# A change to a kernel

A Trainium2 kernel in raw Bass. Each change is traced through the code before it is run; then its result is given, and at the end why.

## The inputs

From the reference program:

~~~python
kernel_name = 'mk_adj_preln_d4_adj_256_8db07b'
~~~

The reference program's inputs, by name, type and shape:

~~~text
x: float32 [128, 64, 256]
adj: float32 [64, 64]
L0_gnn_Wg0: float32 [256, 256]
L0_gnn_bg0: float32 [256]
L0_gnn_Wg1: float32 [256, 256]
L0_gnn_bg1: float32 [256]
L0_gnn_Wih: float32 [4, 1024, 256]
L0_gnn_Whh: float32 [4, 1024, 256]
L0_gnn_bih: float32 [4, 1024]
L0_gnn_bhh: float32 [4, 1024]
L1_gnn_W_lin: float32 [256, 256]
L1_gnn_W_val: float32 [256, 256]
L1_gnn_a: float32 [4, 64]
L1_gnn_W_out: float32 [256, 256]
L1_gnn_src: int32 [512]
L1_gnn_dst: int32 [512]
L2_gnn_W1: float32 [512, 256]
L2_gnn_b1: float32 [512]
L2_gnn_g1: float32 [512]
L2_gnn_be1: float32 [512]
L2_gnn_W2: float32 [256, 512]
L2_gnn_b2: float32 [256]
L2_gnn_g2: float32 [256]
L2_gnn_be2: float32 [256]
L3_gnn_W: float32 [256, 256]
L3_gnn_a: float32 [512, 1]
~~~

## The kernel

This version passes the check below. Parts that the changes do not touch are left out, as marked.

~~~python
from contextlib import ExitStack
import concourse.bass as bass
from concourse import mybir
F32 = mybir.dt.float32
F32R = mybir.dt.float32r
I32 = mybir.dt.int32
ALU = mybir.AluOpType
ACT = mybir.ActivationFunctionType
AX = mybir.AxisListType
P = 128
BATCH, NODES, D = 128, 64, 256
ROWS = BATCH * NODES
KD = D // P
TILE_GRAPHS = P // NODES
GT = 4
GROWS = GT * P
NG = ROWS // GROWS
# ... lines 18 to 23 left out
KH = HID2 // P
# ... lines 25 to 30 left out
NX = 4
# ... lines 32 to 77 left out
class Late:
    ROWS_AT, CONSTS_AT, RANK_AT = 212864, 212352, 208256
    def __init__(self, core, a):
# ... lines 81 to 107 left out
        self.stored = []
class Tables:
    BYTES = 22016
    def __init__(self, core, at, late):
# ... lines 112 to 157 left out
        for g in range(TILE_GRAPHS):
            r = slice(g * NODES, (g + 1) * NODES)
# ... lines 160 to 166 left out
    def __init__(self, eng, sem, n=0):
        self.eng, self.sem, self.n = eng, sem, n
# ... lines 169 to 172 left out
def gcn_phase(core, x, w, bg, adj_t, HT, wih, lstm_first):
    nc = core.nc
    NB = 4
    NI = NG // NB
    STAGES = 4
    with ExitStack() as ctx:
# ... lines 179 to 183 left out
        HI0, LO0, HI1 = (slice(i * P // 4, i * P // 4 + 1) for i in range(3))
# ... lines 185 to 209 left out
        out_done = core.sem("a_out")
# ... lines 211 to 221 left out
        with nc.Block() as block:
            @block.sync
            def _(sp):
                sp.dma_start(xt[0], x[0]).then_inc(x_in[0], 16)
                sp.wait_ge(zeroed, 1)
                for g in range(TILE_GRAPHS):
                    r = slice(g * NODES, (g + 1) * NODES)
# ... lines 229 to 255 left out
            def _(dve):
# ... lines 257 to 263 left out
                def moment(it, b):
# ... lines 265 to 271 left out
                    V.tensor_tensor(ve[b][:, :], ve[b][:, :], mv[b][:, :, 1], ALU.add).then_inc(var_eps, 1)
                def normalise(it, b):
                    dve.wait_ge(rstd_ready, n(it, b))
                    for j in range(GT):
                        last = V.tensor_scalar(xt[b][:, j, :], xt[b][:, j, :], mv[b][:, j, 0:1],
                                               rstd[b][:, j:j + 1], ALU.subtract, ALU.mult)
# ... lines 278 to 285 left out
                def row_sums():
                    lo_rows = slice(P // 4, P // 2)
# ... lines 288 to 312 left out
                def body(it):
                    more = not (isinstance(it, int) and it == NI - 1)
                    for s in range(1, STAGES - 1):
                        for b in range(NB):
# ... lines 317 to 322 left out
                            if not more and s == 2:
                                cols = slice(b * D, (b + 1) * D)
# ... lines 325 to 330 left out
            def _(act):
# ... lines 332 to 335 left out
                def body(it):
# ... lines 337 to 349 left out
                    for b in range(NB):
                        act.wait_ge(mm_done, mm(it, STAGES - 1, b))
                        nc.scalar.activation(HTg[:, :, NB * it + b, :], pV[b], ACT.Relu).then_inc(out_done, 1)
# ... lines 353 to 356 left out
            def _(pe):
# ... lines 358 to 365 left out
                def neighbours(it, s, b, rows):
                    pe.wait_ge(hi_done, half(it, s, b))
                    for k in range(KD):
                        c = slice(k * P, (k + 1) * P)
# ... lines 370 to 373 left out
                def body(it):
                    for b in range(NB):
                        wait(pe, out_done, n(it, b) - NB)
# ... lines 377 to 381 left out
                    for b in range(NB):
                        halves_ready(it, 1, b)
                        for f in range(KD):
                            c = slice(f * P, (f + 1) * P)
# ... lines 386 to 390 left out
                    for b in range(NB):
                        halves_ready(it, 2, b)
                        for j in range(GT):
                            c = slice(j * P, (j + 1) * P)
# ... lines 395 to 405 left out
def lstm_phase(core, wih, whh, bih, bhh, HT, first, spill, spilled, x, tables, late):
    nc = core.nc
    NC4 = 4 * D
    I, F, G, O = range(4)
    SIG = {I: ACT.Sigmoid, F: ACT.Sigmoid, G: ACT.Tanh, O: ACT.Sigmoid}
    with ExitStack() as ctx:
# ... lines 412 to 480 left out
        with nc.Block() as block:
            @block.sync
            def _(sp):
# ... lines 484 to 497 left out
                for i in range(SPILLS):
                    if i == 2:
                        sp.wait_ge(gate_mm, end.gate(1, end.p - 1, 0, 1) + 4)
                        sp.wait_ge(spilled[0], 16)
                        for b in range(2):
                            part = slice(b * GROWS, (b + 1) * GROWS)
# ... lines 504 to 506 left out
                    part = slice(i * rows, (i + 1) * rows)
                    sp.dma_start(spill[:, :, part], HT[:, :, part]).then_inc(spilled[min(i, 1)], 16)
            @block.tensor
            def _(pe):
                for plan in plans:
                    slot = plan.p % 2
                    wait(pe, w_ready, w_count[plan.p - 1])
                    def body(it, plan=plan, slot=slot):
                        for t in range(plan.p):
                            for b in range(2):
                                for s in range(2):
# ... lines 518 to 527 left out
                                    for g in plan.order(t):
                                        c = slice(g * D + s * P, g * D + s * P + P)
# ... lines 530 to 561 left out
            def _(pool):
                for plan in plans[1:]:
                    def body(it, plan=plan):
                        for t in range(1, plan.p):
                            for b in range(2):
                                for s in range(2):
                                    pool.wait_ge(gate_act, plan.gate(it, t, b, s) + 2)
                                    nc.gpsimd.tensor_tensor(gate[s][:, I, 0:plan.n], gate[s][:, I, 0:plan.n],
                                                            gate[s][:, G, 0:plan.n], ALU.mult).then_inc(ig_ready, 1)
# ... lines 571 to 580 left out
            def _(dve):
                dve.wait_ge(bias_in, 32)
                nc.vector.tensor_tensor(bias[:, :, :], bias[:, :, :], bias2[:, :, :], ALU.add).then_inc(bias_ready, 1)
# ... lines 584 to 602 left out
                def sort_keys():
# ... lines 604 to 607 left out
                    V.scalar_tensor_tensor(out=tables.key_row[:, :], in0=tables.src_row[:, :], scalar=float(EDGES),
                                           in1=tables.iota_row[:, :], op0=ALU.mult, op1=ALU.add)
                    link(V.scalar_tensor_tensor(out=tables.key_col[:, :], in0=tables.src_col[:, :], scalar=float(EDGES),
                                                in1=tables.iota_col[:, :], op0=ALU.mult, op1=ALU.add))
# ... lines 612 to 614 left out
                def count_less(first, end):
                    link(V.tensor_reduce(tables.rank[:, first:end], tables.less[:, first:end, :], AX.X, ALU.add))
# ... lines 617 to 620 left out
                def spread_ends():
# ... lines 622 to 625 left out
                    V.tensor_reduce(tab["strip"][:, :], tab["ident"][:, :].rearrange("p (s c) -> p c s", c=SLOTS)[:, 0:HEADS, :],
                                    AX.X, ALU.add)
                    link(V.memset(tab["sign"][:, :, :], 0.0))
                def degrees():
                    link(V.tensor_tensor(tables.eye2[:, :], tab["ident"][:, 0:NODES], tab["ident"][:, NODES:], ALU.add))
                    V.tensor_tensor(tables.an_t2[:, :], tables.an_t2[:, :], tables.eye2[:, :], ALU.add)
                    link(V.tensor_tensor(tables.an[:, :], tables.adj2[:, :], tables.eye2[:, :], ALU.add))
                    link(V.tensor_tensor(tables.diag[:, :], tables.an[:, :], tables.eye2[:, :], ALU.mult))
                    link(V.tensor_tensor(tables.an[:, :], tables.an[:, :], tables.an_t2[:, :], ALU.add))
                    link(V.tensor_tensor(tables.an[:, :], tables.an[:, :], tables.diag[:, :], ALU.subtract))
                    V.tensor_reduce(tables.deg[:, :], tables.an[:, :], AX.X, ALU.add).then_inc(tables.deg_ready, 1)
                def fold():
                    link(V.scalar_tensor_tensor(out=tables.a_abs[:, :], in0=tables.a_row[:, :], scalar=-1.0, in1=tables.a_row[:, :],
                                                op0=ALU.mult, op1=ALU.max))
                    for k in range(KD):
                        V.scalar_tensor_tensor(out=tables.wq[:, k, :], in0=tables.w_raw[:, 0, k, :], scalar=1.0 - LEAK,
                                               in1=tables.a_abs[:, :], op0=ALU.mult, op1=ALU.mult)
                        last = V.scalar_tensor_tensor(out=tables.prod[:, k, :], in0=tables.w_raw[:, 0, k, :], scalar=LEAK,
                                                      in1=tables.a_row[:, :], op0=ALU.mult, op1=ALU.mult)
                    link(last)
                def signs():
                    V.tensor_reduce(tab["wl"][:, :, 0:HEADS], tables.prod[:, :, :].rearrange("p k (h d) -> p k h d", h=HEADS), AX.X, ALU.add)
# ... lines 648 to 650 left out
                    for k in range(KD):
                        for h in range(2):
                            r, col = slice(h * DH, (h + 1) * DH), SLOTS - 2 + h
# ... lines 654 to 658 left out
                def scale_columns():
                    dve.wait_ge(tables.root_ready, 2)
                    link(V.tensor_scalar(tables.scaled[:, :], tables.eye2[:, :], tables.dcol[:, 0:1], None, ALU.mult))
# ... lines 662 to 690 left out
                for plan in plans:
                    n, T = plan.n, plan.p
                    after = plans[plan.p] if plan.p < SKIPS else None
                    def body(it, end=False, plan=plan, after=after, n=n, T=T):
                        for t in range(T):
                            for b in range(2):
                                for s in range(2):
# ... lines 698 to 710 left out
                                    if t == 0:
                                        dve.wait_ge(gate_act, g0 + 2)
                                        nc.vector.tensor_tensor(c, gate[s][:, I, 0:n], gate[s][:, G, 0:n],
                                                                ALU.mult).then_inc(cell_ready, 1)
                                    else:
                                        dve.wait_ge(gate_act, g0 + 3)
                                        nc.vector.tensor_tensor(c, gate[s][:, F, 0:n], c, ALU.mult).then_inc(fc_ready, 1)
                                        dve.wait_ge(fc_ready, plan.later(it, t, b, s) + 1)
                                        dve.wait_ge(ig_ready, plan.later(it, t, b, s) + 1)
                                        nc.vector.tensor_tensor(c, c, gate[s][:, I, 0:n], ALU.add).then_inc(cell_ready, 1)
                                    dve.wait_ge(gate_act, g0 + ng)
                                    dve.wait_ge(tanh_ready, un + 1)
                                    if t == T - 1:
                                        nc.vector.tensor_tensor(plan.windows(it, b, s, t), plan.flat(gate[s][:, O, :]),
                                                                plan.flat(tc[s][:, :]), ALU.mult).then_inc(h_ready, 1)
                                    else:
                                        nc.vector.tensor_tensor(tc[s][:, 0:n], gate[s][:, O, 0:n], tc[s][:, 0:n],
                                                                ALU.mult).then_inc(h_ready, 1)
# ... lines 729 to 756 left out
def edge_attention(core, x, x2, tables, h_rows, spilled, pairs, late):
# ... lines 758 to 760 left out
    NJ = QT // GT
# ... lines 762 to 765 left out
    with ExitStack() as ctx:
# ... lines 767 to 795 left out
        pTr = pT[:, :, :].rearrange("p k (a d) -> p (k a) d", d=D)
# ... lines 797 to 800 left out
        names = ("half_set t1 x1_done stats var_eps rstd_ready normed t2 h_hi h_lo u_mm s_hi  s_lo "
                 "lin_mm lin_row lin_t lin_done z_mm r_done e_mm soft exp_done at_mm "
                 "at_hi at_lo pairs_made full_mm inverse full_done dst_mm dst_done yT_mm y_hi y_lo o_mm x2_done moved").split()
        sem = {n: core.sem("c_" + n) for n in names}
# ... lines 805 to 811 left out
        total, inv = work[:, 2, 0:NODES], work[:, 2, NODES:2 * NODES]
        halves = (slice(0, NODES), slice(NODES, P))
# ... lines 814 to 817 left out
        with nc.Block() as block:
            @block.sync
            def _(sp):
# ... lines 821 to 835 left out
                def body(q, last=False):
# ... lines 837 to 845 left out
                    if last:
                        sp.wait_ge(sem["t2"], NG)
                        for b in range(2):
                            sp.wait_ge(x1_out[b], 16 * NG // 2)
# ... lines 850 to 872 left out
                for b in range(NR):
                    late.stored.append((x1_moved[b], 32 * NQ * NH // NR))
            @block.gpsimd
            def _(pool):
# ... lines 877 to 879 left out
                def normalise(q, m):
# ... lines 881 to 889 left out
                    nc.gpsimd.tensor_tensor(xn[:, NT:, :], xn[:, NT:, :], rstd[:, NT:].unsqueeze(2).to_broadcast(shape),
                                            ALU.mult).then_inc(sem["normed"], 1)
                def make_pairs(first, end):
                    for n in range(first, end):
                        c, half = n // 2, slice(n % 2 * NODES // 2, (n % 2 + 1) * NODES // 2)
                        shape = [P, NODES // 2, NODES]
                        nc.gpsimd.tensor_tensor(pairs[:, c, :].rearrange("p (i j) -> p i j", j=NODES)[:, half, :],
                                                tab["src"][:, c, half].unsqueeze(2).to_broadcast(shape),
                                                tab["dst"][:, c, :].unsqueeze(1).to_broadcast(shape),
                                                ALU.mult).then_inc(sem["pairs_made"], 1)
# ... lines 900 to 916 left out
            def _(pe):
                def turn_back(q, m):
# ... lines 919 to 922 left out
                    for t in range(GT):
                        for k in range(KD):
                            last = nc.tensor.transpose(pTr[:, t, k * P:(k + 1) * P],
# ... lines 926 to 935 left out
                def linear(q, m):
                    G = NJ * q + m
                    pe.wait_ge(sem["h_hi"], G + 1)
                    pe.wait_ge(sem["h_lo"], G + 1)
# ... lines 940 to 950 left out
                def project(q, m, t):
# ... lines 952 to 954 left out
                    c = slice(t * P, (t + 1) * P)
# ... lines 956 to 964 left out
                        nc.tensor.matmul(pZ[i % 2][:, k, :], keys[:, i, k * P:(k + 1) * P], tab["both"][:, :],
                                         start=True, stop=True).then_inc(sem["z_mm"], 1)
# ... lines 967 to 982 left out
                    nc.tensor.matmul(pE, lin[:, 0:P], f32(tab["both"][:, :]), start=False, stop=True).then_inc(sem["e_mm"], 1)
# ... lines 984 to 988 left out
                def fill(q, n):
# ... lines 990 to 995 left out
                    cols = slice(n * EDGES, (n + 1) * EDGES)
# ... lines 997 to 1027 left out
                def project_out(q, h):
# ... lines 1029 to 1033 left out
                    for t in range(GT // 2):
                        for k in range(KD):
                            c = slice((GT // 2 * k + t) * P, (GT // 2 * k + t + 1) * P)
                            last = mm3(nc, pO[b][:, t * D:(t + 1) * D], yT_hi[b][:, c], yT_lo[b][:, c],
                                       tab["wo_hi"][:, k, :], tab["wo_lo"][:, k, :], k == 0, k == KD - 1)
                    last.then_inc(sem["o_mm"], 1)
# ... lines 1040 to 1142 left out
            def _(act):
# ... lines 1144 to 1189 left out
                def body(q, last=False):
# ... lines 1191 to 1199 left out
                    for h in range(NH):
                        act.wait_ge(sem["yT_mm"], NH * q + h + 1)
                        if h >= 2:
                            act.wait_ge(sem["o_mm"], NH * q + h - 1)
# ... lines 1204 to 1223 left out
            def _(dve):
                V = nc.vector
                def add_x(q, m):
                    G = NJ * q + m
                    dve.wait_ge(sem["t1"], G + 1)
                    V.tensor_tensor(xt[m % 2][:, :, :], pTr, xt[m % 2][:, :, :], ALU.add).then_inc(sem["x1_done"], 1)
# ... lines 1230 to 1237 left out
                def moments(q, m):
# ... lines 1239 to 1246 left out
                    V.tensor_tensor(ve[:, :], ve[:, :], mv[:, :, 1], ALU.add).then_inc(sem["var_eps"], 1)
                def normalise(q, m):
# ... lines 1249 to 1251 left out
                    for t in range(NT):
                        last = V.tensor_scalar(xn[:, t, :], xt[m % 2][:, t, :], mv[:, t, 0:1],
                                               rstd[:, t:t + 1], ALU.subtract, ALU.mult)
                    last.then_inc(sem["normed"], 1)
                def lo_halves(q, m):
                    dve.wait_ge(sem["h_hi"], NJ * q + m + 1)
                    V.scalar_tensor_tensor(out=hT_lo[m % 2][:, :, :], in0=pT[:, :, :], scalar=0.0,
                                           in1=f32(hT_hi[m % 2][:, :, :]), op0=ALU.max, op1=ALU.subtract).then_inc(sem["h_lo"], 1)
                def split_lin(q, m):
# ... lines 1261 to 1268 left out
                    tiles = slice(GT * (m % NJ), GT * (m % NJ) + GT)
                    for i, r in enumerate(halves):
                        last = V.tensor_copy(rows[r, i, :, tiles, :], part[r])
# ... lines 1272 to 1283 left out
                def softmax_step(q, n):
                    w = [work[:, i, :] for i in range(4)]
                    cut = tab["cut"]
                    if n == 0:
                        dve.wait_ge(sem["e_mm"], q + 1)
                        ins = V.tensor_tensor(w[0], pE, tab["log_w"][:, :], ALU.add)
                    if n == 1:
                        ins = V.tensor_tensor_scan(w[1], cut[:, 0:EDGES], w[0], 0.0, ALU.add, ALU.max)
                    if n == 2:
                        ins = V.tensor_tensor_scan(w[2][:, ::-1], cut[:, EDGES:0:-1], w[1][:, ::-1], 0.0, ALU.add, ALU.max)
# ... lines 1294 to 1301 left out
                def share(q, n):
                    rows, nodes = pD[n % (2 * KD)].rearrange("p (i j) -> p i j", j=NODES), slice(n * IF, (n + 1) * IF)
                    at = SOFT * q + 4 + 2 * n
                    dve.wait_ge(sem["full_mm"], NF * q + n + 1)
                    V.tensor_reduce(total[:, nodes], rows, AX.X, ALU.add).then_inc(sem["soft"], 1)
# ... lines 1307 to 1309 left out
                    V.reciprocal(inv[:, nodes], total[:, nodes]).then_inc(sem["inverse"], 1)
                    dve.wait_ge(sem["inverse"], NF * q + n + 1)
                    V.tensor_tensor(full[:, n * EDGES:(n + 1) * EDGES].rearrange("p (i j) -> p i j", j=NODES), rows,
                                    inv[:, nodes].unsqueeze(2).to_broadcast([P, IF, NODES]), ALU.mult).then_inc(sem["full_done"], 1)
# ... lines 1314 to 1347 left out
                def body(q, last=False):
# ... lines 1349 to 1360 left out
                    def add_out(h):
                        dve.wait_ge(sem["o_mm"], NH * q + h + 1)
                        dve.wait_ge(x1_moved[h % NR], 32 * ((NH // NR) * q + h // NR) + 16)
                        part = x1[h % NR][:, :, :].rearrange("p a d -> p (a d)")
                        V.tensor_tensor(part, pO[h % 2], part, ALU.add).then_inc(sem["x2_done"], 1)
                    lo_of_sums(0)
                    for h in range(NH):
                        if h + 1 < NH:
                            lo_of_sums(h + 1)
                        add_out(h)
# ... lines 1371 to 1375 left out
                def edge_rows():
                    V.tensor_tensor(tab["both"][:, :], oh_s, oh_d, ALU.add)
                    dve.wait_ge(tables.products, CHOSEN)
                    V.tensor_tensor(picked, pZ[0][0:NODES, 0, :], oh_d[0:NODES, :], ALU.mult).then_inc(tables.made, 1)
                    V.scalar_tensor_tensor(out=late.hat[:, :], in0=tables.an_t2[:, :], scalar=tables.dcol[:, 0:1],
                                           in1=pE[:, 0:NODES], op0=ALU.mult, op1=ALU.mult).then_inc(tables.made, 1)
# ... lines 1382 to 1384 left out
                    link(V.tensor_scalar(tab["cut"][:, :], tab["cut"][:, :], 1.0, BIG, ALU.subtract, ALU.mult))
                def edge_weight():
                    dve.wait_ge(tables.products, WEIGHED)
                    V.tensor_scalar(weight, pZ[0][:, 1, :], LOG_EPS, None, ALU.add).then_inc(tables.made, 1)
# ... lines 1389 to 1423 left out
def conv_first(core, x2, H1, st1, W2, mhalf, late):
    nc = core.nc
    NI = NG // 2
    with ExitStack() as ctx:
# ... lines 1428 to 1439 left out
        pW = ps("d_pW", [P, KH, GROWS])
        names = ("half_set step w1_ready hat_ready stats var_eps rstd_ready normed "
                 "h_done agg_mm g_hi_done g_lo_done w1_mm h1_done").split()
        sem = {n: core.sem("d_" + n) for n in names}
        H1g = H1.rearrange("p k (g c) -> p k g c", c=GROWS)
        with nc.Block() as block:
            @block.sync
            def _(sp):
                for stored, count in late.stored:
                    sp.wait_ge(stored, count)
# ... lines 1450 to 1455 left out
            def _(pool):
# ... lines 1457 to 1461 left out
                with pool.Fori(0, NG) as g:
                    root(g)
            @block.tensor
            def _(pe):
# ... lines 1466 to 1474 left out
                def aggregate(g, b):
                    pe.wait_ge(sem["h_done"], g + 1)
                    for k in range(KD):
                        c = slice(k * P, (k + 1) * P)
# ... lines 1479 to 1482 left out
                def first(g, b):
                    pe.wait_ge(sem["g_hi_done"], g + 1)
                    pe.wait_ge(sem["g_lo_done"], g + 1)
                    for m in range(KH):
                        wait(pe, sem["h1_done"], KH * (g - 1) + m + 1)
                        c = slice(m * P, (m + 1) * P)
                        for k in range(KD):
                            last = mm3(nc, pW[:, m, :], w1_hi[:, k, c], w1_lo[:, k, c], g_hi[b][:, k, :], g_lo[b][:, k, :],
# ... lines 1491 to 1493 left out
                first(NG - 1, 1)
            @block.scalar
            def _(act):
                act.wait_ge(late.cols_in, 16 * len(late.cols))
                def keep(g, first, end):
                    for m in range(first, end):
                        act.wait_ge(sem["w1_mm"], KH * g + m + 1)
                        nc.scalar.activation(H1g[:, m, g, :], pW[:, m, :], ACT.Identity, bias=b1[:, m:m + 1])\
# ... lines 1502 to 1507 left out
                def body(it):
                    for b in range(2):
# ... lines 1510 to 1514 left out
                        if not (isinstance(g, int) and g == NG - 1):
# ... lines 1516 to 1519 left out
                keep(NG - 1, 0, KH)
            @block.vector
            def _(dve):
                V = nc.vector
                link = Chain(dve, sem["step"])
                def moments(g, b):
# ... lines 1526 to 1536 left out
                    V.tensor_tensor(ve[:, :], ve[:, :], mv[:, :, 1], ALU.add).then_inc(sem["var_eps"], 1)
                def normalise(g, b):
# ... lines 1539 to 1541 left out
                    for t in range(GT):
                        last = V.tensor_scalar(xn[b][:, t, :], xt[b][:, t, :], mv[:, t, 0:1], rstd[:, t:t + 1],
                                               ALU.subtract, ALU.mult)
# ... lines 1545 to 1555 left out
                for g in range(TILE_GRAPHS):
                    r = slice(g * NODES, (g + 1) * NODES)
# ... lines 1558 to 1563 left out
                def body(it):
                    for b in range(2):
                        g = 2 * it + b
                        if not (isinstance(g, int) and g == NG - 1):
# ... lines 1568 to 1574 left out
                        if not (isinstance(g, int) and g >= NG - 2):
                            moments(g + 2, b)
                        if isinstance(g, int) and g == NG - 2:
                            split_w2()
                both_ends(dve, NI, body)
                for g in (NG - 2, NG - 1):
                    for m in range(KH):
                        measure(g, m)
def row_buffers(H1):
    free = H1[:, KD:, :].rearrange("p k (g t d) -> p (k g) t d", t=GT, d=D)
    return ([free[:, at + b] for b in range(n)] for at, n in ((0, NX), (NX, 2), (NX + 2, 2)))
def conv_second(core, a, x2, H1, st1, st2, W2, mhalf, late):
    nc = core.nc
    NI = NG // 2
    with ExitStack() as ctx:
# ... lines 1590 to 1598 left out
        names = "consts cleared folds halves first_relu first_lo step affine_ready relu_done hi_done lo_done o_mm o_done".split()
        sem = {n: core.sem("f_" + n) for n in names}
# ... lines 1601 to 1607 left out
        with nc.Block() as block:
            @block.sync
            def _(sp):
                for t, src in loads:
                    sp.dma_start(t, src).then_inc(sem["consts"], 16)
                sp.wait_ge(sem["relu_done"], NG)
# ... lines 1614 to 1616 left out
            def _(pool):
# ... lines 1618 to 1626 left out
                for i in range(2):
                    wait(pool, sem["folds"], i)
                    nc.gpsimd.tensor_tensor(late.prod[:, :, :], late.w_raw[:, :, :],
                                            late.a_row[:, i, :].unsqueeze(1).to_broadcast([P, KD, D]), ALU.mult).then_inc(sem["cleared"], 1)
# ... lines 1631 to 1633 left out
            def _(dve):
# ... lines 1635 to 1639 left out
                V.tensor_scalar(ve[:, :], mv[:, :, 1], EPS, None, ALU.add).then_inc(late.var_eps, 1)
                dve.wait_ge(late.rstd, 1)
                link(V.tensor_tensor(scale[:, :], g1[:, :], rstd[:, :], ALU.mult))
                link(V.tensor_tensor(moved[:, :], mv[:, :, 0], scale[:, :], ALU.mult))
                V.tensor_tensor(shift[:, :], be1[:, :], moved[:, :], ALU.subtract).then_inc(sem["affine_ready"], 1)
                def split(g, b):
                    dve.wait_ge(sem["relu_done"], g + 1)
                    wait(dve, sem["o_mm"], g - 1)
                    V.tensor_copy(r_hi[b][:, :, :], r[b][:, :, :]).then_inc(sem["hi_done"], 1)
                    dve.wait_ge(sem["hi_done"], g + 1)
                    V.tensor_tensor(r_lo[b][:, :, :], r[b][:, :, :], f32(r_hi[b][:, :, :]), ALU.subtract)\
                        .then_inc(sem["lo_done"], 1)
# ... lines 1652 to 1668 left out
                def fold(i):
                    dve.wait_ge(sem["cleared"], CLEARED + i + 1)
                    V.tensor_reduce(late.wa[:, :, i:i + 1], late.prod[:, :, :], AX.X, ALU.add).then_inc(sem["folds"], 1)
                def last_weights():
                    pair = slice(S1, 2 * S2, S2)
# ... lines 1674 to 1677 left out
                    for h in range(TILE_GRAPHS):
                        rows = slice(h * NODES, (h + 1) * NODES)
                        V.tensor_scalar(late.mask[rows, :, rows], late.adj2[rows, :].unsqueeze(1).to_broadcast([NODES, GT, NODES]),
                                        0.0, MASK, ALU.is_equal, ALU.mult)
                split_first()
                def body(it):
                    for b in range(2):
                        g = 2 * it + b
                        if not (isinstance(g, int) and g == NG - 1):
                            split(g + 1, 1 - b)
                        if isinstance(g, int) and g == NG - 2:
# ... lines 1689 to 1695 left out
                measure(NG - 1)
            @block.scalar
            def _(act):
# ... lines 1699 to 1707 left out
                def keep(g, b):
                    wait(act, sem["o_done"], g)
                    act.wait_ge(sem["o_mm"], g + 1)
# ... lines 1711 to 1716 left out
                def body(it):
                    for b in range(2):
                        g = 2 * it + b
                        if not (isinstance(g, int) and g >= NG - 2):
# ... lines 1721 to 1723 left out
                            act.wait_ge(sem["consts"], 16 * len(loads))
                            nc.scalar.activation(late.w_hi[:, :, :], late.w_raw[:, :, :], ACT.Copy).then_inc(sem["halves"], 1)
                            nc.scalar.activation(late.ident_r[:, :], late.ident[:, :], ACT.Copy)
                both_ends(act, NI, body)
            @block.tensor
            def _(pe):
                def body(it):
                    for b in range(2):
                        g = 2 * it + b
                        first = isinstance(g, int) and g == 0
                        if not first:
                            pe.wait_ge(sem["lo_done"], g + 1)
                        wait(pe, sem["o_done"], g - 1)
                        for m in range(KD):
                            c = slice(m * P, (m + 1) * P)
                            for k in range(KH):
                                if first and m == 0:
                                    if k < KH - 1:
                                        pe.wait_ge(sem["first_lo"], k + 1)
                                    else:
                                        pe.wait_ge(sem["lo_done"], 1)
                                last = mm3(nc, pO[b][:, m, :], W2[0][:, k, c], W2[1][:, k, c], r_hi[b][:, k, :],
                                           r_lo[b][:, k, :], k == 0, k == KH - 1)
                        last.then_inc(sem["o_mm"], 1)
                peeled(pe, NI, body)
def dense_attention(core, x2, out, H1, st2, mhalf, late):
    nc = core.nc
    NI = NG // NX
    with ExitStack() as ctx:
        sb, ps = allocator(nc, ctx)
        ident, ident_r, w_hi, w_lo, wa_hi, wa_lo, mask = (late.ident, late.ident_r, late.w_hi, late.w_lo, late.wa_hi, late.wa_lo,
                                                          late.mask)
        g2, be2, own, other = late.cols["g2"], late.cols["be2"], late.own, late.other
        mv2, ve2, rstd2 = sb("e_mv2", [P, KD, 2]), sb("e_ve2", [P, KD]), sb("e_rstd2", [P, KD])
        scale, shift, moved = sb("e_scale", [P, KD]), sb("e_shift", [P, KD]), sb("e_moved", [P, KD])
        y = sb("e_y", [P, KD, GROWS])
        x3, xt, res = row_buffers(H1)
        xn = sb("e_xn", [P, GT, D])
        st, mv, ve, rstd = sb("e_st", [P, GT, 6]), sb("e_mv", [P, GT, 2]), sb("e_ve", [P, GT]), sb("e_rstd", [P, GT])
        off = sb("e_off", [P, GT])
        hT_hi, hT_lo = ([sb(f"e_hT{n}{b}", [P, KD, GROWS], F32R) for b in range(2)] for n in ("hi", "lo"))
        v = [sb(f"e_v{b}", [P, GT, D]) for b in range(2)]
        e = sb("e_e", [P, GT, NODES])
        top, total, inv = sb("e_top", [P, GT]), sb("e_total", [P, GT]), [sb(f"e_inv{b}", [P, GT]) for b in range(2)]
        prob = sb("e_prob", [P, GT, P])
        probT = sb("e_probT", [P, GT, P])
        pT = ps("e_pT", [P, KD, GROWS])
        pW, pO = ps("e_pW", [P, GT, D]), ps("e_pO", [P, GT, D])
        pS, pP = ps("e_pS", [P, GT, P]), ps("e_pP", [P, GT, P])
# ... lines 1773 to 1779 stand in the diff
        H1g = H1.rearrange("p k (g c) -> p k g c", c=GROWS)
        blocks = [slice(h * NODES, (h + 1) * NODES) for h in range(TILE_GRAPHS)]
        SOFT = 5
        def exists(g):
            return not isinstance(g, int) or 0 <= g < NG
        def steps(eng, step):
            def body(it):
                for b in range(NX):
                    step(NX * it + b, b)
            both_ends(eng, NI, body)
        with nc.Block() as block:
            @block.sync
            def _(sp):
                def step(g, b):
                    if exists(g + 2):
                        sp.wait_ge(sem["x3_done"], g + 1)
                        sp.dma_start(xt[b % 2], x2[g + 2]).then_inc(landed[b % 2], 16)
                    if exists(g - 2):
# ... lines 1798 to 1808 stand in the diff
                nc.gpsimd.tensor_tensor(rstd2[:, :], ve2[:, :], mhalf[:, 0:KD], ALU.pow).then_inc(late.rstd, 1)
                def root(g):
                    pool.wait_ge(sem["var_eps"], g + 1)
                    wait(pool, sem["normed"], g)
                    nc.gpsimd.tensor_tensor(rstd[:, :], ve[:, :], mhalf[:, :], ALU.pow).then_inc(sem["rstd_ready"], 1)
                peeled(pool, NG, root)
            @block.tensor
            def _(pe):
                def rows(g):
                    pe.wait_ge(sem["y_done"], g + 1)
                    if isinstance(g, int) and g <= 2:
                        wait(pe, sem["h_lo"], min(g, 1))
                        wait(pe, sem["x3_done"], g)
                    else:
                        pe.wait_ge(sem["h_lo"], g - 1)
                    for t in range(GT):
                        for k in range(KD):
                            last = nc.tensor.transpose(pTr[:, t, k * P:(k + 1) * P], y[:, k, t * P:(t + 1) * P], ident[:, :])
                    last.then_inc(sem["t1"], 1)
                def turn(g):
                    pe.wait_ge(sem["normed"], g + 1)
                    if not (isinstance(g, int) and g == 0):
                        pe.wait_ge(sem["x3_done"], g + 2 if exists(g + 1) else NG)
                    for t in range(GT):
                        for k in range(KD):
                            last = nc.tensor.transpose(pT[:, k, t * P:(t + 1) * P], xn[:, t, k * P:(k + 1) * P], ident[:, :])
                    last.then_inc(sem["t2"], 1)
                def rank_rows(g, b):
                    hi, lo = hT_hi[b % 2], hT_lo[b % 2]
                    pe.wait_ge(sem["h_lo"], g + 1)
                    pe.wait_ge(sem["h_hi"], g + 1)
                    wait(pe, sem["e_done"], 2 * g)
                    flat = pS[:, :, :].rearrange("p t r -> p (t r)")
                    for k in range(KD):
                        last = mm3(nc, flat, wa_hi[:, k, :], wa_lo[:, k, :], hi[:, k, :], lo[:, k, :], k == 0, k == KD - 1)
                    last.then_inc(sem["rank_mm"], 1)
                def score(g):
                    pe.wait_ge(sem["own_done"], g + 1)
                    pe.wait_ge(sem["other_done"], g + 1)
                    nc.tensor.matmul(pS[:, :, :].rearrange("p t r -> p (t r)"), ident_r[:, :],
                                     mask[:, :, :].rearrange("p t r -> p (t r)"), start=True, stop=False)
                    for t in range(GT):
                        c = slice(t * P, (t + 1) * P)
                        last = nc.tensor.matmul(pS[:, t, :], own[:, c], other[:, c], start=False, stop=t == GT - 1)
                    last.then_inc(sem["s_mm"], 1)
                def project(g, b, tiles):
                    hi, lo = hT_hi[b % 2], hT_lo[b % 2]
                    wait(pe, sem["v_done"], g)
                    for t in tiles:
                        c = slice(t * P, (t + 1) * P)
                        for k in range(KD):
                            last = mm3(nc, pW[:, t, :], hi[:, k, c], lo[:, k, c], w_hi[:, k, :], w_lo[:, k, :],
                                       k == 0, k == KD - 1)
                    if GT - 1 in tiles:
                        last.then_inc(sem["w_mm"], 1)
                def attend(g, b):
                    pe.wait_ge(sem["v_done"], g + 1)
                    pe.wait_ge(sem["p_done"], g + 1)
                    wait(pe, sem["out_done"], g)
                    for t in range(GT):
                        last = nc.tensor.matmul(pO[:, t, :], probT[:, t, :], v[b % 2][:, t, :], start=True, stop=True)
                    last.then_inc(sem["o_mm"], 1)
                def turn_prob(g):
                    pe.wait_ge(sem["exp_done"], 2 * g + 2)
                    wait(pe, sem["p_done"], g)
                    for t in range(GT):
                        last = nc.tensor.transpose(pP[:, t, :], prob[:, t, :], ident[:, :])
                    last.then_inc(sem["t3"], 1)
                rows(0)
                turn(0)
                rows(1)
                rows(2)
                def step(g, b):
                    rank_rows(g, b)
                    project(g, b, range(GT // 2))
                    if exists(g + 1):
                        turn(g + 1)
                    score(g)
                    project(g, b, range(GT // 2, GT))
                    if exists(g - 1):
                        attend(g - 1, b - 1)
# ... lines 1890 to 1897 stand in the diff
                    wait(act, sem["t1"], g)
                    for k in range(KD):
                        last = nc.scalar.activation(y[:, k, :], H1g[:, k, g, :], ACT.Identity, bias=shift[:, k:k + 1],
                                                    scale=scale[:, k:k + 1])
                    last.then_inc(sem["y_done"], 1)
                def normalise(g, b):
                    act.wait_ge(sem["off_ready"], g + 1)
                    wait(act, sem["t2"], g)
                    for t in range(GT):
                        last = nc.scalar.activation(xn[:, t, :], x3[b % NX][:, t, :], ACT.Identity, bias=off[:, t:t + 1],
                                                    scale=rstd[:, t:t + 1])
                    last.then_inc(sem["normed"], 1)
                def relu(g, b):
                    act.wait_ge(sem["t2"], g + 1)
                    wait(act, sem["w_mm"], g - 1)
                    nc.scalar.activation(hT_hi[b % 2][:, :, :], pT[:, :, :], ACT.Relu).then_inc(sem["h_hi"], 1)
                act.wait_ge(sem["step"], KD + 3)
                second_norm(0)
                normalise(0, 0)
                second_norm(1)
                relu(0, 0)
                normalise(1, 1)
                second_norm(2)
                def step(g, b):
                    act.wait_ge(sem["rank_mm"], g + 1)
                    nc.scalar.activation(own[S1:S1 + 1, :], pS[S1:S1 + 1, :, :].rearrange("p t r -> p (t r)"), ACT.Copy)\
                        .then_inc(sem["own_done"], 1)
                    if exists(g + 3):
                        second_norm(g + 3)
                    act.wait_ge(sem["s_mm"], g + 1)
                    wait(act, sem["exp_done"], 2 * g)
                    for r in blocks:
                        nc.scalar.activation(e[r, :, :], pS[r, :, r], ACT.Copy).then_inc(sem["e_done"], 1)
                    if exists(g + 1):
                        relu(g + 1, b + 1)
                    act.wait_ge(sem["soft"], SOFT * g + 3)
                    wait(act, sem["t3"], g)
                    for r in blocks:
                        nc.scalar.activation(prob[r, :, r], e[r, :, :], ACT.Exp).then_inc(sem["exp_done"], 1)
                    act.wait_ge(sem["w_mm"], g + 1)
                    wait(act, sem["o_mm"], g - 1)
                    nc.scalar.activation(v[b % 2][:, :, :], pW[:, :, :], ACT.Copy).then_inc(sem["v_done"], 1)
                    if exists(g + 2):
                        normalise(g + 2, b + 2)
                    act.wait_ge(sem["t3"], g + 1)
                    nc.scalar.activation(probT[:, :, :], pP[:, :, :], ACT.Copy).then_inc(sem["p_done"], 1)
                steps(act, step)
            @block.vector
            def _(dve):
# ... lines 1947 to 1950 left out
                V.tensor_scalar(ve2[:, :], mv2[:, :, 1], EPS, None, ALU.add).then_inc(late.var_eps, 1)
                dve.wait_ge(late.rstd, 2)
                link(V.tensor_tensor(scale[:, :], g2[:, :], rstd2[:, :], ALU.mult))
                link(V.tensor_tensor(moved[:, :], mv2[:, :, 0], scale[:, :], ALU.mult))
                link(V.tensor_tensor(shift[:, :], be2[:, :], moved[:, :], ALU.subtract))
                def add_x(g, b):
                    dve.wait_ge(landed[b % 2], 8 * (g - b % 2) + 16)
                    dve.wait_ge(sem["t1"], g + 1)
                    wait(dve, sem["out_done"], g - 3)
                    V.tensor_tensor(x3[b % NX], pTr, xt[b % 2], ALU.add).then_inc(sem["x3_done"], 1)
                def measure(g, b):
                    dve.wait_ge(sem["x3_done"], g + 1)
                    for t in range(GT):
                        last = V.bn_stats(st[:, t, :], x3[b % NX][:, t, :])
# ... lines 1965 to 1972 left out
                    V.tensor_tensor(ve[:, :], ve[:, :], mv[:, :, 1], ALU.add).then_inc(sem["var_eps"], 1)
                def offset(g):
                    dve.wait_ge(sem["rstd_ready"], g + 1)
                    wait(dve, sem["normed"], g)
                    V.scalar_tensor_tensor(out=off[:, :], in0=mv[:, :, 0], scalar=-1.0, in1=rstd[:, :], op0=ALU.mult,
                                           op1=ALU.mult).then_inc(sem["off_ready"], 1)
                def lo_halves(g, b):
                    dve.wait_ge(sem["h_hi"], g + 1)
                    V.scalar_tensor_tensor(out=hT_lo[b % 2][:, :, :], in0=pT[:, :, :], scalar=0.0, in1=f32(hT_hi[b % 2][:, :, :]),
                                           op0=ALU.max, op1=ALU.subtract).then_inc(sem["h_lo"], 1)
                def add_out(g, b):
                    dve.wait_ge(sem["o_mm"], g + 1)
                    if not (isinstance(g, int) and g < 2):
                        dve.wait_ge(stored[b % 2], 8 * (g - b % 2))
                    for t in range(GT):
                        last = V.scalar_tensor_tensor(out=res[b % 2][:, t, :], in0=pO[:, t, :], scalar=inv[b % 2][:, t:t + 1],
                                                      in1=x3[b % NX][:, t, :], op0=ALU.mult, op1=ALU.add)
                    last.then_inc(sem["out_done"], 1)
                add_x(0, 0)
                measure(0, 0)
                V.memset(prob[:, :, :], 0.0)
                offset(0)
                lo_halves(0, 0)
                add_x(1, 1)
                measure(1, 1)
                offset(1)
                def step(g, b):
                    n = [0]
                    def link(ins):
                        n[0] += 1
                        ins.then_inc(sem["soft"], 1)
                        dve.wait_ge(sem["soft"], SOFT * g + n[0])
                    if exists(g + 2):
                        add_x(g + 2, b + 2)
                    dve.wait_ge(sem["own_done"], g + 1)
                    V.tensor_copy(other[S2:S2 + 1, :], pS[S2:S2 + 1, :, :].rearrange("p t r -> p (t r)"))\
                        .then_inc(sem["other_done"], 1)
                    if exists(g + 2):
                        measure(g + 2, b + 2)
                    dve.wait_ge(sem["e_done"], 2 * g + 2)
                    link(V.scalar_tensor_tensor(out=e[:, :, :], in0=e[:, :, :], scalar=LEAK, in1=e[:, :, :],
                                                op0=ALU.mult, op1=ALU.max))
                    link(V.tensor_reduce(top[:, :], e[:, :, :], AX.X, ALU.max))
                    link(V.tensor_tensor(e[:, :, :], e[:, :, :], top[:, :].unsqueeze(2).to_broadcast([P, GT, NODES]), ALU.subtract))
                    if exists(g + 2):
                        offset(g + 2)
                    if exists(g + 1):
                        lo_halves(g + 1, b + 1)
                    dve.wait_ge(sem["exp_done"], 2 * g + 2)
                    link(V.tensor_reduce(total[:, :], prob[:, :, :], AX.X, ALU.add))
# ... lines 2023 to 2030 stand in the diff
        H1 = sb("H1", [P, KH, ROWS])[:, :, :]
        mhalf = sb("half", [P, GT])
        st1, st2 = sb("st1", [P, KH, NG, 6]), sb("st2", [P, KD, NG, 6])
        with ExitStack() as inner:
            sb2, _ = allocator(core.nc, inner)
            W2 = [sb2(f"w2_{n}", [P, KH, D], F32R) for n in ("hi", "lo")]
            conv_first(core, x2, H1, st1, W2, mhalf, late)
            conv_second(core, a, x2, H1, st1, st2, W2, mhalf, late)
        dense_attention(core, x2, out, H1, st2, mhalf, late)
def build(nc, args):
    with ExitStack() as ctx:
        core = Core(nc, ctx)
        def groups(rows):
            return rows.rearrange("(g t p) d -> g p t d", t=GT, p=P)
        x = groups(args["x"].rearrange("b n d -> (b n) d"))
        out = groups(args["out"].rearrange("b n d -> (b n) d"))
        x2 = groups(nc.dram_tensor("x2_scratch", [ROWS, D], F32).ap())
        with ExitStack() as first:
            at = -(-nc.sbuf_base // 32) * 32
            HT = first.enter_context(nc.sbuf_tensor("HT", [P, KD, ROWS], F32))[:, :, :]
            pairs = nc.alloc_sbuf_tensor_at("edge_pairs", [P, EC, NODES * NODES], F32R, offset=at)[:, :, :]
            spill = nc.dram_tensor("h_scratch", [P, KD, ROWS], F32).ap()
            spilled = [core.sem(f"h_spilled_{n}") for n in ("first", "rest")]
            late = Late(core, args)
            tables = Tables(core, at + 4 * KD * ROWS, late)
            with ExitStack() as lstm:
                ahead = lstm_first_weights(allocator(nc, lstm)[0])
                gcn_phase(core, x, args["gcn_w"], args["gcn_b"], args["adj_t"], HT, args["wih"], ahead)
                lstm_phase(core, args["wih"], args["whh"], args["bih"], args["bhh"], HT, ahead, spill, spilled,
                           x, tables, late)
            attention_layer(core, x, x2, spill.rearrange("p k (g c) -> p k g c", c=GROWS), spilled, pairs, tables, late)
        later_layers(core, args, x2, out, late)
def layouts(inp):
    import numpy as np
    def chunks(w):
        return np.ascontiguousarray(w.reshape(-1, P, w.shape[1]).transpose(1, 0, 2))
    def alike(v):
        return np.ascontiguousarray(np.broadcast_to(v.reshape(1, -1), (P, v.size)))
    def columns(v):
        return np.ascontiguousarray(v.reshape(-1, P).T)
    def gates(b):
        return np.ascontiguousarray(b.reshape(SKIPS, -1, P).transpose(2, 0, 1))
    i = {k: np.asarray(v) for k, v in inp.items()}
    edge = np.arange(EDGES, dtype=np.float32)
    return {
        "x": i["x"], "adj": i["adj"], "adj_t": np.ascontiguousarray(i["adj"].T), "ident": np.eye(P, dtype=np.float32),
# ... lines 2077 to 2104 left out
~~~

## The check

Each version is built for the chip and then run in the instruction-level simulator with its race detector on. The run must end, and the outputs must be finite and agree with the reference within bounds. A version can fail by a data race, a semaphore race, a deadlock, NaN or inf, wrong values, a read of memory that it has not written, or a refusal by the build. The simulator fills memory that was never written with NaN and refuses most reads of bytes that still belong to an earlier tile.

## Change 1, to the kernel above

~~~diff
--- before.py
+++ after.py
@@ -1773,7 +1773,7 @@
         pTr = pT[:, :, :].rearrange("p k (a d) -> p (k a) d", d=D)
         names = ("step y_done t1 x3_done stats var_eps "
                  "rstd_ready off_ready normed t2 h_hi h_lo w_mm rank_mm own_done other_done s_mm e_done v_done soft exp_done t3 "
-                 "p_done o_mm out_done").split()
+                 "p_done o_mm out_done tail_mm tail_done").split()
         sem = {n: core.sem("e_" + n) for n in names}
         landed = late.again_in
         stored = [core.sem(f"e_stored{b}") for b in range(2)]
@@ -1798,11 +1798,14 @@
                         sp.wait_ge(sem["out_done"], g - 1)
                         sp.dma_start(out[g - 2], res[b % 2]).then_inc(stored[b % 2], 16)
                 steps(sp, step)
-                for g in range(NG - 2, NG):
-                    sp.wait_ge(sem["out_done"], g + 1)
-                    sp.dma_start(out[g], res[g % 2]).then_inc(stored[g % 2], 16)
-                for b in range(2):
-                    sp.wait_ge(stored[b], 16 * NG // 2)
+                sp.wait_ge(sem["out_done"], NG - 1)
+                sp.dma_start(out[NG - 2], res[NG % 2]).then_inc(stored[NG % 2], 16)
+                for i in range(2):
+                    tiles = slice(i * GT // 2, (i + 1) * GT // 2)
+                    sp.wait_ge(sem["tail_done"], i + 1)
+                    sp.dma_start(out[NG - 1][:, tiles, :], res[(NG - 1) % 2][:, tiles, :]).then_inc(stored[(NG - 1) % 2], 16)
+                sp.wait_ge(stored[NG % 2], 16 * NG // 2)
+                sp.wait_ge(stored[(NG - 1) % 2], 16 * NG // 2 + 16)
             @block.gpsimd
             def _(pool):
                 pool.wait_ge(late.var_eps, 2)
@@ -1890,8 +1893,15 @@
                     if exists(g + 3):
                         rows(g + 3)
                     turn_prob(g)
+                def attend_last():
+                    pe.wait_ge(sem["v_done"], NG)
+                    pe.wait_ge(sem["p_done"], NG)
+                    pe.wait_ge(sem["h_lo"], NG)
+                    for t in range(GT):
+                        nc.tensor.matmul(pTr[:, t, :], probT[:, t, :], v[(NG - 1) % 2][:, t, :], start=True, stop=True)\
+                            .then_inc(sem["tail_mm"], 1)
                 steps(pe, step)
-                attend(NG - 1, NX - 1)
+                attend_last()
             @block.scalar
             def _(act):
                 def second_norm(g):
@@ -2023,8 +2033,17 @@
                     link(V.reciprocal(inv[b % 2][:, :], total[:, :]))
                     if exists(g - 1):
                         add_out(g - 1, b - 1)
+                def add_last():
+                    b = NG - 1
+                    dve.wait_ge(stored[b % 2], 16 * (NG // 2 - 1))
+                    for t in range(GT):
+                        dve.wait_ge(sem["tail_mm"], t + 1)
+                        last = V.scalar_tensor_tensor(out=res[b % 2][:, t, :], in0=pTr[:, t, :], scalar=inv[b % 2][:, t:t + 1],
+                                                      in1=x3[b % NX][:, t, :], op0=ALU.mult, op1=ALU.add)
+                        if t % 2:
+                            last.then_inc(sem["tail_done"], 1)
                 steps(dve, step)
-                add_out(NG - 1, NX - 1)
+                add_last()
 def later_layers(core, a, x2, out, late):
     with ExitStack() as ctx:
         sb, _ = allocator(core.nc, ctx)
~~~

### Trace

1. The diff, hunk by hunk.
 - Names: adds semaphores `tail_mm` and `tail_done`.
 - Sync queue: group 14 is stored on `out_done` ≥ 15. Group 15 leaves in two DMAs of two tiles each on `tail_done`. The final waits become `stored[0]` ≥ 128 and `stored[1]` ≥ 144.
 - PE: `attend(NG - 1, NX - 1)` becomes `attend_last()`, which writes `pTr` (the memory of `pT`) instead of `pO`, with one `tail_mm` increment per tile.
 - DVE: `add_out(NG - 1, NX - 1)` becomes `add_last()`, which reads `pTr[:, t, :]` after `tail_mm` ≥ t + 1 and increments `tail_done` after t = 1 and t = 3.

2. Constants. ROWS = 128 · 64 = 8192, GROWS = 4 · 128 = 512, NG = 16, NX = 4, NI = 4, GT = 4, D = 256 and KD = 2.

3. Store counts. Do the totals match the waits? `stored[0]` takes groups 0, 2, ..., 14: eight DMAs, 128, and `16 * NG // 2` = 128. `stored[1]` takes groups 1, 3, ..., 13: seven DMAs, 112, then two tail DMAs for 144, and `16 * NG // 2 + 16` = 144. Both final waits ask for everything ever posted, so partial counts of the two tail DMAs in flight together cannot satisfy them early.

4. The wait on `stored[1]` in `add_last`. The value is 16 · (8 − 1) = 112, the full count of groups 1 to 13. Could a tail DMA supply part of it? The first tail DMA is behind `sp.wait_ge(sem["tail_done"], i + 1)`, and `tail_done` rises only after this wait has passed. Only the earlier seven can fill it. The old code asked 8 · (15 − 1) = 112 as well.

5. `out_done` now ends at 15. Who needs 16? The DVE step for g = 15 calls `add_out(14, 2)`, which brings it to 15. The sync loop's last trip waits for g − 1 = 14 before storing group 13, and the tail waits for 15. `attend` asks at most 14 and `add_x(15, ...)` asks 12. The removed wait for 16 was the old store of group 15. No stuck wait follows.

6. Indices. The old `attend` used `v[3 % 2]` = `v[1]`, and the new one uses `v[15 % 2]` = `v[1]`. In `add_last`, b = 15 gives `res[1]`, `inv[1]` and `x3[3]`, as b = 3 did before. `inv[1]` was written in step 15 by `link(V.reciprocal(...))`, whose wait completes before `add_last`. `x3[3]` was last written by `add_x(15, ...)` in step 13, and no later group exists. `out[NG - 1][:, tiles, :]` and `res[1][:, tiles, :]` are both [128, 2, 256] with tiles 0:2 and 2:4.

7. Is `pT` free when `attend_last` begins? The last row transposes into it are `rows(15)` in PE step 12, read by `add_x(15)`. The last feature transposes are `turn(15)` in PE step 14. Their readers are `relu(15)` on ACT, ending in `h_hi` = 16, and `lo_halves(15)` on DVE, which waits for that `h_hi` and ends in `h_lo` = 16. The new line `pe.wait_ge(sem["h_lo"], NG)` therefore covers both readers. `p_done` ≥ 16 and `v_done` ≥ 16 cover `probT` and `v[1]`. The dropped `out_done` wait protected `pO`, which this function no longer writes, so `add_out(14)` may read `pO` meanwhile in its own banks.

8. Operands. An fp32 matmul into PSUM is legal, and each output is 256 fp32 columns, half a bank. The DVE instruction has one PSUM tensor input, `pTr`, one SBUF tensor, `x3`, and an SBUF pointer scalar, the mix the old `add_out` had with `pO`. Each matmul has `start=True`, which clears written-bits over the whole bank but leaves data. Nothing accumulates afterwards, so the tile already computed keeps its values.

9. Banks of `pTr`. `pT` is [128, 2, 512] fp32: 4096 bytes per partition, two banks of 2 KiB. `rearrange("p k (a d) -> p (k a) d", d=D)` gives four tiles of 1024 bytes. Tiles 0 and 1 lie in the bank of k = 0, and tiles 2 and 3 lie in the bank of k = 1. All 128 partitions, so all four quadrants, are touched by every tile.

10. Does the DVE read a bank while PE still writes it? Running it by hand:
 - PE issues matmul t = 0 into the first bank and its completion raises `tail_mm` to 1. Matmul t = 1 follows with no wait between, into the other half of the same bank.
 - DVE at t = 0 passes `dve.wait_ge(sem["tail_mm"], 1)` and starts reading `pTr[:, 0, :]` from the first bank, if it was already waiting there.
 - Nothing makes matmul t = 1 wait for that read, and nothing makes that read wait for `tail_mm` ≥ 2.
 - At t = 2 and t = 3 the same happens in the second bank: the read of tile 2 needs only `tail_mm` ≥ 3, while matmul t = 3 writes the other half of that bank.
 The columns are disjoint, so the values do not overlap. The Trainium skill's PSUM page, however, states that two engines on one bank × quadrant collide even at disjoint columns: a TensorE write against a VectorE read raises `PSUM_COLLISION`, with no arbitration, and the reader mostly gets wrong data. Its rule is to guard by bank, not by address.

11. Can some other order hide it? The DVE reaches `add_last` after `add_out(14, 2)`. PE needs `p_done` ≥ 16, the last ACT copy, before its first tail matmul. DVE's own last work before that is `total`, the reciprocal and `add_out(14)`, which start from `exp_done` = 32. PE must meanwhile do `turn_prob(15)` and wait for ACT. If DVE arrives late, all four matmuls may have finished, but no semaphore enforces that. An order-based race check sees the pair t = 0 read and t = 1 write as unordered on every schedule. Steps 7 and 8 do not alter this, since their waits all lie before the first matmul.

12. Contrast with the replaced path: `attend` raised `o_mm` only from its last matmul, and `add_out` waited once for it, so no bank of `pO` was read and written at the same time. The split by tile removes exactly that separation. `tail_done` per pair of tiles matches the banks, but `tail_mm` per tile does not.

13. Remaining places. The tail DMA of tiles 0 and 1 follows completion of the t = 1 instruction; DVE is a strict FIFO queue, and the old store relied likewise on the last of four. Two more semaphores are requested against the 256 on the core, of which some are reserved; the total is left out and no figure can be formed, a slight risk only.

14. Weighing. Counts, indices, termination and reuse of `pT` close. The unordered access of PE and DVE to one bank of `pT`, at tiles 0/1 and again at 2/3, stays open. The forecast is a refusal by the race detector as a PSUM bank conflict. The remaining doubt is whether the check treats disjoint columns of one bank as conflicting.

Verdict before the run: it fails with a data race (chance of passing: 9 in 100).

### Result

The version failed with a data race.

~~~text
PsumBankConflict: PSUM bank conflict (core 0): DVE READ(e_pT) and the earlier PE WRITE(e_pT) both use PSUM bank 0, partitions 0-31, and nothing orders them: the earlier instruction is PE instruction #10505 and engine DVE is only synchronized with PE instructions through #10504.
Prior Instruction I-14881 :  PE Matmult out=[dt.float32@e_pT_set+256:[[1024, 128], [1, 256]]] in=[dt.float32@e_v1_set+256:[[1024, 128], [1, 256]], dt.float32@e_probT_set+128:[[512, 128], [1, 128]]] start_tensor_calc=True stop_tensor_calc=True tile_size=(128, 128) tile_position=(0, 0)  update:S[e_tail_mm]++1
Current Instruction I-15934 : DVE TensorScalarPtr wait:S[e_tail_mm]>=1 out=[dt.float32@H1_set+23552:[[32768, 128], [1, 256]]] in=[dt.float32@e_pT_set:[[1024, 128], [1, 256]], dt.float32@e_inv1_set:[[4, 128], [1, 1]], dt.float32@H1_set+19456:[[32768, 128], [1, 256]]] op0=AluOpType.mult reverse0=False op1=AluOpType.add reverse1=False apply_transpose=False is_tensor_scalar_addr=False is_scalar_tensor_tensor=True is_tensor_tensor_scan=False negate_second_output=False 
~~~

## Trying a fix

Step 10 found it: PE #10505 is the t = 1 matmul at e_pT_set+256, while DVE's t = 0 read waits only for e_tail_mm >= 1, hence PE through #10504. Both use bank 0. The read needs both matmuls of its bank; tiles 2 and 3 likewise.

~~~diff
--- before.py
+++ after.py
@@ -2038,5 +2038,5 @@
                     dve.wait_ge(stored[b % 2], 16 * (NG // 2 - 1))
                     for t in range(GT):
-                        dve.wait_ge(sem["tail_mm"], t + 1)
+                        dve.wait_ge(sem["tail_mm"], t - t % 2 + 2)
                         last = V.scalar_tensor_tensor(out=res[b % 2][:, t, :], in0=pTr[:, t, :], scalar=inv[b % 2][:, t:t + 1],
                                                       in1=x3[b % NX][:, t, :], op0=ALU.mult, op1=ALU.add)
~~~

The waits become 2, 2, 4, 4, so each read follows both writes of its bank, while the matmuls of tiles 2 and 3 may still run beside reads of the other bank. PE posts four increments in order without waiting on DVE here, so no wait sticks. No memory or semaphore is added. The remaining risk is a second fault behind the first in the tail stores, whose counts of 112, 128 and 144 agree. Chance of passing: 95 in 100.

The patched version passed the check.

The pass confirms that the bank waits of 2, 2, 4, 4 order the reads for the simulator's check; the patched version was not run on a chip. The patch cures the fault and adds no more order than a bank needs. It gives up the overlap of the read of tile 0 or 2 with the matmul of its neighbour. Posting `tail_mm` only at odd t in `attend_last` should serve as well if the waits become 1, 1, 2, 2; with the waits of 2, 2, 4, 4 kept, the DVE would wait for a count of 4 that never comes. That form was not run. The wait at t = 2 was not tested alone.

## Why change 1 failed

The deciding rule, from the Trainium skill's PSUM page, is to order by bank × quadrant, not by address. Before the change, `o_mm` rose once, from the last matmul of `attend`, and `add_out` waited for it.

A chip would be harmed when the accesses overlap: the PSUM page says a TensorE write against a VectorE read on one bank × quadrant raises `PSUM_COLLISION` and mostly returns wrong data (not run).

The trace in hindsight. The forecast was right. Step 10 decided it, on step 9's bank count. Step 14's doubt, whether disjoint columns of one bank conflict, is settled by the message. Step 13's doubt about semaphores is settled too: the patched version keeps `tail_mm` and `tail_done` and builds. The second pair, tiles 2 and 3, is not named by the message; by the same arithmetic it is the same fault, and the patched version orders it as well. The store counts of steps 3 to 5 stay as they are. Besides the semaphore total, which step 13 said could not be formed, the trace leaned on helpers whose definitions are left out: `both_ends` and `wait` for the counts, and `allocator` for `pT` starting on a bank boundary. The runs contradict none of these readings.

To carry over. When one completion count for a group of matmuls is split into a count per tile so that another engine can start early, work out which PSUM bank and which 32-partition quadrants each tile lies in: a tile may be read only if every write by another engine to the same bank and quadrant is ordered before or after the read, even a write at other columns.
